# A change to a kernel

A Trainium2 kernel in raw Bass. Each change is traced through the code before it is run; then its result is given, and at the end why.

## The inputs

The reference program's inputs, by name, type and shape:

~~~text
x: float32 [32, 256, 64]
adj: float32 [256, 256]
L0_gnn_weight: float32 [320, 64]
L0_gnn_bias: float32 [64]
L1_gnn_Wh: float32 [8, 64, 128]
L1_gnn_bh: float32 [8, 128]
L1_gnn_W_out: float32 [1024, 64]
L1_gnn_b_out: float32 [64]
~~~

## The kernel

This version passes the check below. Parts that the changes do not touch are left out, as marked.

~~~python
import concourse.bass as bass
from concourse import mybir
from contextlib import ExitStack
P = 128
NEG_INF = 1e16
SLOPE = 0.01
EPS = 1e-5
MIX = "mix"
SLOTS = [0, 1, 2, 3, 4, 5, MIX, 6, 7]
LAG = dict(y=0, y_hi=0, y_lo=0, scores=0, values=1, weighted=1, mask=1, masked=2, shifted=1, transposed=2,
           exp=2, applied=3, reciprocal=3, normalised=3, part_hi=4, part_lo=3, back=4, back_sb=5,
           projected=5, biased=5, leaky=6, out_hi=6, out_lo=5, out=6)
def graph_block(nc, x, adj, l0_w, l0_b, wh, bh, w_out, b_out, out):
    F32 = mybir.dt.float32
    F32R = mybir.dt.float32r
    ALU = mybir.AluOpType
    ACT = mybir.ActivationFunctionType
    AX = mybir.AxisListType
    B, N, K = x.shape
    HEADS, _, D = wh.shape
    T = N // P
    NM = l0_w.shape[0] // K
    CB = 8
    CHUNKS = B // CB
    PAIRS = CB // 2
    BK = CB * K
    ctx = ExitStack()
    with ctx:
        def sb(name, shape, dt=F32):
            return ctx.enter_context(nc.sbuf_tensor(name, shape, dt))
        def sem(name):
            return ctx.enter_context(nc.semaphore(name))
        bank = [ctx.enter_context(nc.psum_tensor(f"bank{i}", [P, 512], F32)) for i in range(8)]
        ident = sb("ident", [P, P])
# ... lines 35 to 42 left out
        head_wt = sb("head_wt", [D, HEADS, 2, K])
        head_b_rows = sb("head_b_rows", [HEADS, D])
        head_b = sb("head_b", [D, HEADS])
        head_hi = sb("head_hi", [P, HEADS, D], F32R)
        head_lo = sb("head_lo", [P, HEADS, D], F32R)
        gram = sb("gram", [P, HEADS, P], F32R)
        out_w = sb("out_w", [P, HEADS, K])
        out_parts = sb("out_parts", [P, HEADS, 2, K], F32R)
        out_b = sb("out_b", [P, K])
# ... lines 52 to 76 left out
        pz = sb("pz", [P, 3, T, K])
        y = sb("y", [P, 2, N], F32R)
        pz_parts = sb("pz_parts", [P, 2, T, 2, K], F32R)
        pzt = sb("pzt", [P, 2, N], F32R)
        cat_raw = sb("cat_raw", [D, 2, N])
        cat = sb("cat", [D, 2, N])
        cat_hi = sb("cat_hi", [D, 2, N], F32R)
        cat_lo = sb("cat_lo", [D, 2, N], F32R)
        m_parts = sb("m_parts", [K, 2, N])
        m_ht = sb("m_ht", [K, N])
        m_hv = sb("m_hv", [P, T, K + 1])
        m_o = sb("m_o", [P, T, K])
        m_l = sb("m_l", [P, T, K])
        Y, HV, SC, ST, AV, CT, WO, ZT = bank
# ... lines 91 to 115 left out
        s_wt_sb = sem("head_weights_t_in_sbuf")
        s_w_hi = sem("head_weights_high")
        s_w_lo = sem("head_weights_low")
        s_gram = sem("gram_done")
        s_gram_hi = sem("gram_high")
        s_gram_lo = sem("gram_low")
# ... lines 122 to 128 left out
        a_av = sem("applied")
        a_rs = sem("reciprocal")
        a_pz = sem("normalised")
        h_y = sem("head_y_done")
        h_y_hi = sem("head_y_high")
        h_y_lo = sem("head_y_low")
        h_pz_hi = sem("head_normalised_high")
        h_pz_lo = sem("head_normalised_low")
        h_zt = sem("head_normalised_transposed")
        h_zt_sb = sem("head_normalised_t_in_sbuf")
        h_ct = sem("head_projected")
        h_cat = sem("head_projected_with_bias")
        h_lk = sem("head_leaky")
        h_cat_hi = sem("head_leaky_high")
        h_cat_lo = sem("head_leaky_low")
        h_wo = sem("head_projected_out")
        m_read = sem("mix_projection_read_out")
        m_ht_sb = sem("mix_ht_in_sbuf")
        m_tr = sem("mix_values_transposed")
        m_hv_sb = sem("mix_values_in_sbuf")
        m_bias = sem("mix_output_with_bias")
# ... lines 150 to 152 left out
        s_apart = sem("apart")
        MIX_AT = SLOTS.index(MIX)
        class Slot:
# ... lines 156 to 169 left out
            def at_or_later(self, n):
                return type(self.g) is not int or self.n >= n
            def after(self, heads):
                return type(self.g) is not int or self.heads > heads
            def head_before(self, k):
                at = self.at
                while k:
                    at -= 1
                    if SLOTS[at] != MIX:
                        k -= 1
                return slot_at(self.r, at)
        def slot_at(b, at):
            while at < 0:
                at += len(SLOTS)
                b = b - 1
            return Slot(b, at)
        def at_stage(b, p, stage):
            s = slot_at(b, p - LAG[stage])
            return s if s.exists else None
        def head_at(b, p, stage):
            s = at_stage(b, p, stage)
            return None if s is None or s.is_mix else s
        def mix_at(b, p, stage):
            s = at_stage(b, p, stage)
            return s if s is not None and s.is_mix else None
        def last_in_tile(b, p, stage):
            for back in (3, 6):
                s = slot_at(b, p - LAG[stage] - back)
                if s.exists:
                    return s
        def rounds(engine, body):
            body(0)
            body(1)
            with nc.Fori(2, B, engines=[engine]) as b:
                body(b)
            body(B)
            body(B + 1)
        def apart(eng):
            eng.sem_inc(s_apart, 1)
        block = ctx.enter_context(nc.Block())
        @block.sync
        def _(sp):
            xv = x.rearrange("b (p t) k -> p b (t k)", t=T)
            xd = xs[:, :, :, :].rearrange("p b t k -> p b (t k)")
            sp.dma_start(adj_raw[:, :, :], adj.rearrange("(p t) m -> p t m", t=T)).then_inc(s_ld_adj, 16)
            for c in range(CHUNKS):
                sp.dma_start(xd[:, c * CB:(c + 1) * CB, :], xv[:, c * CB:(c + 1) * CB, :]).then_inc(s_ld_x[c], 16)
            ov = out.rearrange("b (p t) k -> p b (t k)", t=T)
            def store(g):
                sp.wait_ge(m_y, g + 1)
                sp.dma_start(ov[:, bass.ds(g, 1), :], xd[:, bass.ds(g, 1), :]).then_inc(s_out, 16)
            with nc.Fori(0, B, engines=[mybir.EngineType.SP]) as g:
                store(g)
            sp.wait_ge(s_out, 16 * B)
        @block.gpsimd
        def _(pool):
# ... lines 226 to 251 left out
            def shift(b, p):
                s = at_stage(b, p, "shifted")
                if s is None:
                    return
                pool.wait_ge(a_nv, s.n)
                apart(pool)
                for t in range(T):
                    here = nv[:, s.at % 3, t, :]
                    last = pool.tensor_scalar(here, here, -1.0, nmax[:, s.at % 3, t:t + 1], ALU.mult, ALU.add)
                last.then_inc(a_dd, 1)
            def product_low(b, p):
                s = at_stage(b, p, "part_lo")
                if s is None:
                    return
                if s.is_mix:
                    pool.wait_ge(a_pz, s.n)
                    apart(pool)
                    pool.tensor_tensor(m_o[:, :, :], pz[:, s.at % 3, :, :],
                                       out_b[:, :].unsqueeze(1).broadcast_to([P, T, K]), ALU.add).then_inc(m_bias, 1)
                    return
                pool.wait_ge(h_pz_hi, s.heads)
                apart(pool)
                pool.tensor_tensor(pz_parts[:, s.kind % 2, :, 1, :], pz[:, s.at % 3, :, :],
                                   pz_parts[:, s.kind % 2, :, 0, :].bitcast(F32), ALU.subtract).then_inc(h_pz_lo, 1)
            def out_low(b, p):
                s = at_stage(b, p, "out_lo")
                if s is None:
                    return
                if s.is_mix:
                    pool.wait_ge(m_lk, s.mixes)
                    apart(pool)
                    here = xs[:, bass.ds(s.g, 1), :, :].rearrange("p b t k -> p (b t) k")
                    pool.tensor_tensor(here, m_l[:, :, :], here, ALU.add).then_inc(m_y, 1)
                    return
                pool.wait_ge(h_cat_hi, s.heads)
                if s.after(2):
                    pool.wait_ge(h_wo, s.heads - 2)
                apart(pool)
                pool.tensor_tensor(cat_lo[:, s.kind % 2, :], cat[:, s.kind % 2, :],
                                   cat_hi[:, s.kind % 2, :].bitcast(F32), ALU.subtract).then_inc(h_cat_lo, 1)
            def attend(b):
                for p in range(len(SLOTS)):
                    shift(b, p)
                    product_low(b, p)
                    out_low(b, p)
            rounds(mybir.EngineType.Pool, attend)
        @block.scalar
        def _(act):
            def ln_act(n):
                act.wait_ge(s_ln, 4 * n + 2)
                act.activation(sq[:, :, :, :], hn[:, n % 2, :, :, :], ACT.Square).then_inc(s_ln_sq, 1)
                act.wait_ge(s_ln, 4 * n + 3)
                act.activation(ln_std[:, :], ln_var[:, :], ACT.Sqrt, scale=1.0 / K, bias=eps[:, :]).then_inc(s_ln_std, 1)
            def adj_copy():
                act.wait_ge(s_adj_tp, 1)
                act.activation(adj_t[:, :, :].rearrange("p t n -> p (t n)"), bank[0][:, :], ACT.Copy).then_inc(s_adj_t, 1)
# ... lines 308 to 324 left out
            for c in range(CHUNKS):
                conv_act(c)
                if c + 2 < CHUNKS:
                    ln_act(c + 2)
            act.activation(head_hi[:, :, :], head_w[:, :, :], ACT.Copy).then_inc(s_w_hi, 1)
            act.activation(out_parts[:, :, 0, :], out_w[:, :, :], ACT.Copy).then_inc(s_w_hi, 1)
            act.wait_ge(s_wt, 1)
            for r in range(2):
                act.activation(head_wt[:, :, r, :], bank[0][:, :].rearrange("d (h k) -> d h k", h=HEADS),
                               ACT.Copy).then_inc(s_wt_sb, 1)
            act.activation(head_b[:, :], bank[1][:, 0:HEADS], ACT.Copy).then_inc(s_wt_sb, 1)
            for i in range(2):
                act.wait_ge(s_gram, i + 1)
                act.activation(gram[:, 4 * i:4 * i + 4, :].rearrange("p h k -> p (h k)"), bank[2 + i][:, :],
                               ACT.Copy).then_inc(s_gram_hi, 1)
            def doubled(c):
                act.wait_ge(s_hn, CHUNKS + T * (c + 1))
                if c >= 2:
                    act.wait_ge(s_xt, PAIRS * (c - 1))
                zc = z[:, c * CB:(c + 1) * CB, :, 0:K].rearrange("p b t k -> p t b k")
                for r in range(2):
                    act.activation(z_two[c % 2][:, :, :, r, :], zc, ACT.Copy).then_inc(s_two, 1)
# ... lines 347 to 350 left out
            for i in range(B // 2):
                act.wait_ge(s_xt, i + 1)
                act.activation(zt_hi[:, 2 * i:2 * i + 2, :].rearrange("k b n -> k (b n)"), bank[i % 2][:, :],
                               ACT.Copy).then_inc(s_xt_hi, 1)
                if i % PAIRS == PAIRS - 1 and i // PAIRS + 2 < CHUNKS:
                    ln_act(CHUNKS + i // PAIRS + 2)
                    doubled(i // PAIRS + 2)
            def y_high(b, p):
                s = at_stage(b, p, "y_hi")
                if s is None:
                    return
                if s.is_mix:
                    act.wait_ge(h_wo, (s.g + 1) * HEADS)
                    for r in range(2):
                        last = act.activation(m_parts[:, r, :], WO[r * K:(r + 1) * K, 0:N], ACT.Copy)
                    last.then_inc(m_read, 1)
                    return
                act.wait_ge(h_y, s.heads)
                if s.after(2):
                    act.wait_ge(a_sc, s.head_before(2).n)
                act.activation(y[:, s.kind % 2, :], Y[:, 0:N], ACT.Copy).then_inc(h_y_hi, 1)
            def values(b, p):
                s = mix_at(b, p, "values")
                if s is not None:
                    act.wait_ge(m_tr, s.mixes)
                    act.activation(m_hv[:, :, 0:K], HV[:, 0:T * K].rearrange("p (t k) -> p t k", t=T),
                                   ACT.Copy).then_inc(m_hv_sb, 1)
            def exponentials(b, p):
                s = at_stage(b, p, "exp")
                if s is None:
                    return
                act.wait_ge(a_st, s.n)
                before = last_in_tile(b, p, "exp")
                if before is not None:
                    act.wait_ge(a_av, before.n)
                act.activation(pt[:, s.at % 3, :, :].rearrange("p t n -> p (t n)"), ST[:, :], ACT.Exp).then_inc(a_pt, 1)
            def normalise(b, p):
                s = at_stage(b, p, "normalised")
                if s is None:
                    return
                act.wait_ge(a_rs, s.n)
                before = last_in_tile(b, p, "normalised")
                if before is not None:
                    act.wait_ge(m_bias if before.is_mix else h_pz_lo, before.mixes if before.is_mix else before.heads)
                for t in range(T):
                    last = act.activation(pz[:, s.at % 3, t, :], AV[:, t * (K + 1):t * (K + 1) + K], ACT.Copy,
                                          scale=rs[:, s.at % 3, t:t + 1])
                last.then_inc(a_pz, 1)
            def product_high(b, p):
                s = head_at(b, p, "part_hi")
                if s is None:
                    return
                act.wait_ge(a_pz, s.n)
                if s.after(2):
                    act.wait_ge(h_zt, s.heads - 2)
                act.activation(pz_parts[:, s.kind % 2, :, 0, :], pz[:, s.at % 3, :, :], ACT.Copy).then_inc(h_pz_hi, 1)
            def back_to_sbuf(b, p):
                s = head_at(b, p, "back_sb")
                if s is None:
                    return
                act.wait_ge(h_zt, s.heads)
                if s.after(2):
                    act.wait_ge(h_ct, s.heads - 2)
                act.activation(pzt[:, s.kind % 2, :], ZT[:, 0:N], ACT.Copy).then_inc(h_zt_sb, 1)
            def add_bias(b, p):
                s = head_at(b, p, "biased")
                if s is None:
                    return
                act.wait_ge(h_ct, s.heads)
                if s.after(2):
                    act.wait_ge(h_lk, s.heads - 2)
                act.activation(cat_raw[:, s.kind % 2, :], CT[:, 0:N], ACT.Identity, bias=head_b[:, s.kind:s.kind + 1])\
                   .then_inc(h_cat, 1)
            def out_high(b, p):
                s = head_at(b, p, "out_hi")
                if s is None:
                    return
                act.wait_ge(h_lk, s.heads)
                if s.after(2):
                    act.wait_ge(h_wo, s.heads - 2)
                act.activation(cat_hi[:, s.kind % 2, :], cat[:, s.kind % 2, :], ACT.Copy).then_inc(h_cat_hi, 1)
            def attend(b):
                for p in range(len(SLOTS)):
                    back_to_sbuf(b, p)
                    values(b, p)
                    product_high(b, p)
                    y_high(b, p)
                    out_high(b, p)
                    normalise(b, p)
                    exponentials(b, p)
                    add_bias(b, p)
            rounds(mybir.EngineType.Activation, attend)
        @block.vector
        def _(dve):
# ... lines 445 to 462 left out
                def wide(a):
                    return a[:, :].unsqueeze(2).broadcast_to([P, CB * T, K])
# ... lines 465 to 482 left out
            def first_norm(c):
                dve.wait_ge(s_ld_x[c], 16)
                if c >= 2:
                    dve.wait_ge(s_pt, 2 * (c - 1))
                layernorm(c, c)
            first_norm(0)
            first_norm(1)
            for c in range(CHUNKS):
                for t in range(T):
                    dve.wait_ge(s_cm, 3 * T * c + 2 * T + t + 1)
                    dve.wait_ge(s_xb, c + 1)
                    dve.tensor_tensor(xs[:, c * CB:(c + 1) * CB, t, :],
                                      bank[6 + t][:, :].rearrange("p (b k) -> p b k", b=CB),
                                      xb[:, c % 2, :, t, :], ALU.add).then_inc(s_x1, 1)
                if c + 2 < CHUNKS:
                    first_norm(c + 2)
            dve.wait_ge(s_w_hi, 2)
            dve.tensor_tensor(head_lo[:, :, :], head_w[:, :, :], head_hi[:, :, :].bitcast(F32), ALU.subtract).then_inc(s_w_lo, 1)
            dve.tensor_tensor(out_parts[:, :, 1, :], out_w[:, :, :], out_parts[:, :, 0, :].bitcast(F32), ALU.subtract).then_inc(s_w_lo, 1)
            for i in range(2):
                dve.wait_ge(s_gram_hi, i + 1)
                part = gram[K:P, 4 * i:4 * i + 4, :].rearrange("p h k -> p (h k)")
                dve.tensor_tensor(part, bank[2 + i][K:P, :], part.bitcast(F32), ALU.subtract).then_inc(s_gram_lo, 1)
            def low_parts(c):
                for i in range(c * PAIRS, (c + 1) * PAIRS):
                    dve.wait_ge(s_xt_hi, i + 1)
                    dve.tensor_tensor(zt_lo[:, 2 * i:2 * i + 2, :].rearrange("k b n -> k (b n)"), bank[i % 2][:, :],
                                      zt_hi[:, 2 * i:2 * i + 2, :].bitcast(F32).rearrange("k b n -> k (b n)"),
                                      ALU.subtract).then_inc(s_xt_lo, 1)
# ... lines 512 to 517 left out
            def weigh(b, p):
                s = at_stage(b, p, "weighted")
                if s is not None:
                    dve.wait_ge(a_sc, s.n)
                    dve.tensor_tensor(u[:, s.at % 3, :, :].rearrange("p t n -> p (t n)"), SC[:, :],
                                      neg_adj[:, :, :].rearrange("p t n -> p (t n)"), ALU.mult).then_inc(a_u, 1)
            def mask(b, p):
                s = at_stage(b, p, "mask")
                if s is not None:
                    dve.wait_ge(a_u, s.n)
                    if s.at_or_later(2):
                        dve.wait_ge(a_nv, s.n - 1)
                    dve.tensor_scalar(msk[:, :, :].rearrange("p t n -> p (t n)"),
                                      u[:, s.at % 3, :, :].rearrange("p t n -> p (t n)"), 0.0, NEG_INF,
                                      ALU.is_equal, ALU.mult).then_inc(a_msk, 1)
            def masked(b, p):
                s = at_stage(b, p, "masked")
                if s is None:
                    return
                dve.wait_ge(a_msk, s.n)
                before = last_in_tile(b, p, "masked")
                if before is not None:
                    dve.wait_ge(a_st, before.n)
                apart(dve)
                for t in range(T):
                    last = dve.tensor_tensor_reduce(nv[:, s.at % 3, t, :], msk[:, t, :], u[:, s.at % 3, t, :], 1.0, 3e38,
                                                    ALU.add, ALU.min, nmax[:, s.at % 3, t:t + 1])
                last.then_inc(a_nv, 1)
            def y_low(b, p):
                s = at_stage(b, p, "y_lo")
                if s is None:
                    return
                if s.is_mix:
                    dve.wait_ge(m_read, s.mixes)
                    dve.tensor_tensor(m_ht[:, :], m_parts[:, 0, :], m_parts[:, 1, :], ALU.add).then_inc(m_ht_sb, 1)
                    return
                dve.wait_ge(h_y_hi, s.heads)
                low = y[K:P, s.kind % 2, :]
                dve.tensor_tensor(low, Y[K:P, 0:N], low.bitcast(F32), ALU.subtract).then_inc(h_y_lo, 1)
            def reciprocal(b, p):
                s = at_stage(b, p, "reciprocal")
                if s is None:
                    return
                dve.wait_ge(a_av, s.n)
                before = last_in_tile(b, p, "reciprocal")
                if before is not None:
                    dve.wait_ge(a_pz, before.n)
                dve.reciprocal(rs[:, s.at % 3, :], AV[:, K:T * (K + 1):K + 1]).then_inc(a_rs, 1)
            def leaky(b, p):
                s = at_stage(b, p, "leaky")
                if s is None:
                    return
                if s.is_mix:
                    dve.wait_ge(m_bias, s.mixes)
                    dve.scalar_tensor_tensor(m_l[:, :, :], m_o[:, :, :], SLOPE, m_o[:, :, :],
                                             ALU.mult, ALU.max).then_inc(m_lk, 1)
                    return
                dve.wait_ge(h_cat, s.heads)
                if s.after(2):
                    dve.wait_ge(h_cat_lo, s.heads - 2)
                dve.scalar_tensor_tensor(cat[:, s.kind % 2, :], cat_raw[:, s.kind % 2, :], SLOPE,
                                         cat_raw[:, s.kind % 2, :], ALU.mult, ALU.max).then_inc(h_lk, 1)
            def attend(b):
                for p in range(len(SLOTS)):
                    masked(b, p)
                    weigh(b, p)
                    leaky(b, p)
                    mask(b, p)
                    reciprocal(b, p)
                    y_low(b, p)
            rounds(mybir.EngineType.DVE, attend)
        @block.tensor
        def _(pe):
# ... lines 591 to 634 left out
            for h in range(HEADS):
                pe.transpose(bank[0][:, h * K:(h + 1) * K], head_w[0:K, h, :], ident[0:K, 0:K])
            pe.transpose(bank[1][:, 0:HEADS], head_b_rows[:, :], ident[0:HEADS, 0:HEADS]).then_inc(s_wt, 1)
            pe.wait_ge(s_wt_sb, 3)
            for i in range(2):
                for h in range(4 * i, 4 * i + 4):
                    two = head_wt[:, h, :, :].rearrange("d r k -> d (r k)")
                    last = pe.matmul(bank[2 + i][:, (h % 4) * P:(h % 4 + 1) * P], two, two, start=True, stop=True)
                last.then_inc(s_gram, 1)
# ... lines 644 to 655 left out
            pe.wait_ge(s_gram_lo, 2)
            pe.wait_ge(s_w_lo, 2)
            pe.wait_ge(s_negadj, 1)
            def weights_y(b, p):
                s = head_at(b, p, "y")
                if s is None:
                    return
                if s.after(1):
                    pe.wait_ge(h_y_lo, s.heads - 1)
                for i, part in enumerate((zt_hi, zt_lo)):
                    last = pe.matmul(Y[:, 0:N], gram[:, s.kind, :], part[:, bass.ds(s.g, 1), :].rearrange("k b n -> k (b n)"),
                                     start=(i == 0), stop=(i == 1))
                last.then_inc(h_y, 1)
            def scores(b, p):
                s = at_stage(b, p, "scores")
                if s is None:
                    return
                pe.wait_ge(m_ht_sb if s.is_mix else h_y_lo, s.mixes if s.is_mix else s.heads)
                if s.at_or_later(2):
                    pe.wait_ge(a_u, s.n - 1)
                if s.is_mix:
                    apart(pe)
                    for t in range(T):
                        last = pe.matmul(SC[:, t * N:(t + 1) * N], m_ht[:, t * P:(t + 1) * P], m_ht[:, :],
                                         start=True, stop=True)
                    last.then_inc(a_sc, 1)
                    for t in range(T):
                        last = pe.transpose(HV[:, t * K:(t + 1) * K], m_ht[:, t * P:(t + 1) * P], ident[0:K, 0:K])
                    last.then_inc(m_tr, 1)
                    return
                for t in range(T):
                    for i, part in enumerate((zt_hi, zt_lo)):
                        last = pe.matmul(SC[:, t * N:(t + 1) * N], y[:, s.kind % 2, t * P:(t + 1) * P],
                                         part[:, bass.ds(s.g, 1), :].rearrange("k b n -> k (b n)"),
                                         start=(i == 0), stop=(i == 1))
                last.then_inc(a_sc, 1)
            def transpose(b, p):
                s = at_stage(b, p, "transposed")
                if s is None:
                    return
                pe.wait_ge(a_dd, s.n)
                if s.at_or_later(2):
                    pe.wait_ge(a_pt, s.n - 1)
                for col in range(T):
                    for t in range(T):
                        last = pe.transpose(ST[:, col * N + t * P:col * N + (t + 1) * P],
                                            nv[:, s.at % 3, t, col * P:(col + 1) * P], ident[:, :])
                last.then_inc(a_st, 1)
            def apply(b, p):
                s = at_stage(b, p, "applied")
                if s is None:
                    return
                pe.wait_ge(a_pt, s.n)
                if s.is_mix:
                    pe.wait_ge(m_hv_sb, s.mixes)
                if s.at_or_later(2):
                    pe.wait_ge(a_pz, s.n - 1)
                for t in range(T):
                    for m in range(T):
                        val = m_hv[:, m, :] if s.is_mix else z[:, bass.ds(s.g, 1), m, :].rearrange("p b k -> p (b k)")
                        last = pe.matmul(AV[:, t * (K + 1):(t + 1) * (K + 1)], pt[:, s.at % 3, m, t * P:(t + 1) * P],
                                         val, start=(m == 0), stop=(m == T - 1))
                last.then_inc(a_av, 1)
            def transpose_back(b, p):
                s = head_at(b, p, "back")
                if s is None:
                    return
                pe.wait_ge(h_pz_lo, s.heads)
                if s.after(1):
                    pe.wait_ge(h_zt_sb, s.heads - 1)
                for t in range(T):
                    last = pe.transpose(ZT[:, t * P:(t + 1) * P],
                                        pz_parts[:, s.kind % 2, t, :, :].bitcast(F32).rearrange("p r k -> p (r k)"),
                                        ident[:, :])
                last.then_inc(h_zt, 1)
            def project(b, p):
                s = head_at(b, p, "projected")
                if s is None:
                    return
                pe.wait_ge(h_zt_sb, s.heads)
                if s.after(1):
                    pe.wait_ge(h_cat, s.heads - 1)
                for i, part in enumerate((head_hi, head_lo)):
                    last = pe.matmul(CT[:, 0:N], part[:, s.kind, :], pzt[:, s.kind % 2, :], start=(i == 0), stop=(i == 1))
                last.then_inc(h_ct, 1)
            def project_out(b, p):
                s = head_at(b, p, "out")
                if s is None:
                    return
                pe.wait_ge(h_cat_lo, s.heads)
                if s.kind == 0 and s.after(1):
                    pe.wait_ge(m_read, s.g)
                two = out_parts[:, s.kind, :, :].rearrange("d r k -> d (r k)")
                for i, part in enumerate((cat_hi, cat_lo)):
                    last = pe.matmul(WO[:, 0:N], two, part[:, s.kind % 2, :], start=(s.kind == 0 and i == 0),
                                     stop=(s.kind == HEADS - 1 and i == 1), skip_group_check=True)
                last.then_inc(h_wo, 1)
            def attend(b):
                for p in range(len(SLOTS)):
                    weights_y(b, p)
                    apply(b, p)
                    project(b, p)
                    transpose(b, p)
                    transpose_back(b, p)
                    scores(b, p)
                    project_out(b, p)
            rounds(mybir.EngineType.PE, attend)
_INS = ["x", "adj", "L0_gnn_weight", "L0_gnn_bias", "L1_gnn_Wh", "L1_gnn_bh", "L1_gnn_W_out", "L1_gnn_b_out"]
_OUTS = [((32, 256, 64), "float32")]
def kernel(**inputs):
# ... lines 766 to 771 left out
    for name in _INS:
        a = _np.ascontiguousarray(inputs[name])
        arrays[f"in_{name}_dram"] = a
        args.append(nc.dram_tensor(f"in_{name}_dram", a.shape, _mybir.dt.from_np(a.dtype), kind="ExternalInput").ap())
    for i, (shape, dtype) in enumerate(_OUTS):
        dt = _mybir.dt.from_np(_np.dtype(dtype))
        args.append(nc.dram_tensor(f"out_{i}_dram", shape, dt, kind="ExternalOutput").ap())
# ... lines 779 to 783 left out
~~~

## The check

Each version is built for the chip and then run in the instruction-level simulator with its race detector on. The run must end, and the outputs must be finite and agree with the reference within bounds. A version can fail by a data race, a semaphore race, a deadlock, NaN or inf, wrong values, a read of memory that it has not written, or a refusal by the build. The simulator fills memory that was never written with NaN and refuses most reads of bytes that still belong to an earlier tile.

## Change 1, to the kernel above

~~~diff
--- before.py
+++ after.py
@@ -6,10 +6,10 @@
 SLOPE = 0.01
 EPS = 1e-5
 MIX = "mix"
-SLOTS = [0, 1, 2, 3, 4, 5, MIX, 6, 7]
-LAG = dict(y=0, y_hi=0, y_lo=0, scores=0, values=1, weighted=1, mask=1, masked=2, shifted=1, transposed=2,
-           exp=2, applied=3, reciprocal=3, normalised=3, part_hi=4, part_lo=3, back=4, back_sb=5,
-           projected=5, biased=5, leaky=6, out_hi=6, out_lo=5, out=6)
+SLOTS = [0, 1, 2, 3, 4, 5, 6, 7, MIX]
+LAG = dict(y=0, y_hi=0, read=-1, y_lo=0, scores=1, values=2, weighted=1, mask=2, masked=2, shifted=0,
+           transposed=3, exp=3, applied=4, reciprocal=4, normalised=4, mix_bias=2, back=4, part_hi=5,
+           part_lo=6, projected=7, biased=6, leaky=6, mix_leaky=6, residual=5, out=8)
 def graph_block(nc, x, adj, l0_w, l0_b, wh, bh, w_out, b_out, out):
     F32 = mybir.dt.float32
     F32R = mybir.dt.float32r
@@ -42,12 +42,11 @@
         head_w = sb("head_w", [P, HEADS, D])
         head_wt = sb("head_wt", [D, HEADS, 2, K])
         head_b_rows = sb("head_b_rows", [HEADS, D])
-        head_b = sb("head_b", [D, HEADS])
+        head_b = sb("head_b", [D, 2, HEADS])
         head_hi = sb("head_hi", [P, HEADS, D], F32R)
         head_lo = sb("head_lo", [P, HEADS, D], F32R)
-        gram = sb("gram", [P, HEADS, P], F32R)
+        gram = sb("gram", [P, HEADS, K], F32R)
         out_w = sb("out_w", [P, HEADS, K])
-        out_parts = sb("out_parts", [P, HEADS, 2, K], F32R)
         out_b = sb("out_b", [P, K])
         eps = sb("eps", [P, 1])
         xs = sb("xs", [P, B, T, K])
@@ -74,17 +73,14 @@
         nmax = sb("nmax", [P, 3, T])
         pt = sb("pt", [P, 3, T, N])
         rs = sb("rs", [P, 3, T])
-        pz = sb("pz", [P, 3, T, K])
+        pz = sb("pz", [P, 2, T, 2, K])
         y = sb("y", [P, 2, N], F32R)
-        pz_parts = sb("pz_parts", [P, 2, T, 2, K], F32R)
         pzt = sb("pzt", [P, 2, N], F32R)
-        cat_raw = sb("cat_raw", [D, 2, N])
+        cat_raw = sb("cat_raw", [D, 2, 2, N])
         cat = sb("cat", [D, 2, N])
-        cat_hi = sb("cat_hi", [D, 2, N], F32R)
-        cat_lo = sb("cat_lo", [D, 2, N], F32R)
-        m_parts = sb("m_parts", [K, 2, N])
         m_ht = sb("m_ht", [K, N])
         m_hv = sb("m_hv", [P, T, K + 1])
+        m_pz = sb("m_pz", [P, T, K])
         m_o = sb("m_o", [P, T, K])
         m_l = sb("m_l", [P, T, K])
         Y, HV, SC, ST, AV, CT, WO, ZT = bank
@@ -129,20 +125,16 @@
         a_av = sem("applied")
         a_rs = sem("reciprocal")
         a_pz = sem("normalised")
-        h_y = sem("head_y_done")
+        p_y = sem("pair_y_done")
+        p_zt = sem("pair_normalised_transposed")
         h_y_hi = sem("head_y_high")
         h_y_lo = sem("head_y_low")
-        h_pz_hi = sem("head_normalised_high")
-        h_pz_lo = sem("head_normalised_low")
-        h_zt = sem("head_normalised_transposed")
-        h_zt_sb = sem("head_normalised_t_in_sbuf")
+        h_pzt_hi = sem("head_normalised_t_high")
+        h_pzt_lo = sem("head_normalised_t_low")
         h_ct = sem("head_projected")
         h_cat = sem("head_projected_with_bias")
         h_lk = sem("head_leaky")
-        h_cat_hi = sem("head_leaky_high")
-        h_cat_lo = sem("head_leaky_low")
         h_wo = sem("head_projected_out")
-        m_read = sem("mix_projection_read_out")
         m_ht_sb = sem("mix_ht_in_sbuf")
         m_tr = sem("mix_values_transposed")
         m_hv_sb = sem("mix_values_in_sbuf")
@@ -167,6 +159,12 @@
                 self.mixes = self.g + 1
                 if not self.is_mix:
                     self.heads = self.g * HEADS + (self.kind + 1)
+                    self.pairs = self.g * (HEADS // 2) + (self.kind // 2 + 1)
+                    self.half = self.kind // 2 % 2
+                    self.odd = self.kind % 2
+                    self.rows = slice(self.odd * K, (self.odd + 1) * K)
+                    self.other_rows = slice((1 - self.odd) * K, (2 - self.odd) * K)
+                    self.columns = slice(self.half * N, (self.half + 1) * N)
             def at_or_later(self, n):
                 return type(self.g) is not int or self.n >= n
             def after(self, heads):
@@ -182,6 +180,9 @@
             while at < 0:
                 at += len(SLOTS)
                 b = b - 1
+            while at >= len(SLOTS):
+                at -= len(SLOTS)
+                b = b + 1
             return Slot(b, at)
         def at_stage(b, p, stage):
             s = slot_at(b, p - LAG[stage])
@@ -259,41 +260,36 @@
                     here = nv[:, s.at % 3, t, :]
                     last = pool.tensor_scalar(here, here, -1.0, nmax[:, s.at % 3, t:t + 1], ALU.mult, ALU.add)
                 last.then_inc(a_dd, 1)
-            def product_low(b, p):
-                s = at_stage(b, p, "part_lo")
-                if s is None:
-                    return
-                if s.is_mix:
+            def mix_bias(b, p):
+                s = mix_at(b, p, "mix_bias")
+                if s is not None:
                     pool.wait_ge(a_pz, s.n)
                     apart(pool)
-                    pool.tensor_tensor(m_o[:, :, :], pz[:, s.at % 3, :, :],
-                                       out_b[:, :].unsqueeze(1).broadcast_to([P, T, K]), ALU.add).then_inc(m_bias, 1)
-                    return
-                pool.wait_ge(h_pz_hi, s.heads)
+                    pool.tensor_tensor(m_o[:, :, :], m_pz[:, :, :], out_b[:, :].unsqueeze(1).broadcast_to([P, T, K]),
+                                       ALU.add).then_inc(m_bias, 1)
+            def leaky(b, p):
+                s = head_at(b, p, "leaky")
+                if s is None:
+                    return
+                pool.wait_ge(h_cat, s.heads)
+                if s.after(2):
+                    pool.wait_ge(h_wo, s.heads - 2)
                 apart(pool)
-                pool.tensor_tensor(pz_parts[:, s.kind % 2, :, 1, :], pz[:, s.at % 3, :, :],
-                                   pz_parts[:, s.kind % 2, :, 0, :].bitcast(F32), ALU.subtract).then_inc(h_pz_lo, 1)
-            def out_low(b, p):
-                s = at_stage(b, p, "out_lo")
-                if s is None:
-                    return
-                if s.is_mix:
+                pool.tensor_tensor(cat[:, s.odd, :], cat_raw[:, s.odd, 0, :], cat_raw[:, s.odd, 1, :],
+                                   ALU.subtract).then_inc(h_lk, 1)
+            def residual(b, p):
+                s = mix_at(b, p, "residual")
+                if s is not None:
                     pool.wait_ge(m_lk, s.mixes)
                     apart(pool)
                     here = xs[:, bass.ds(s.g, 1), :, :].rearrange("p b t k -> p (b t) k")
                     pool.tensor_tensor(here, m_l[:, :, :], here, ALU.add).then_inc(m_y, 1)
-                    return
-                pool.wait_ge(h_cat_hi, s.heads)
-                if s.after(2):
-                    pool.wait_ge(h_wo, s.heads - 2)
-                apart(pool)
-                pool.tensor_tensor(cat_lo[:, s.kind % 2, :], cat[:, s.kind % 2, :],
-                                   cat_hi[:, s.kind % 2, :].bitcast(F32), ALU.subtract).then_inc(h_cat_lo, 1)
             def attend(b):
                 for p in range(len(SLOTS)):
+                    leaky(b, p)
+                    mix_bias(b, p)
+                    residual(b, p)
                     shift(b, p)
-                    product_low(b, p)
-                    out_low(b, p)
             rounds(mybir.EngineType.Pool, attend)
         @block.scalar
         def _(act):
@@ -327,16 +323,14 @@
                 if c + 2 < CHUNKS:
                     ln_act(c + 2)
             act.activation(head_hi[:, :, :], head_w[:, :, :], ACT.Copy).then_inc(s_w_hi, 1)
-            act.activation(out_parts[:, :, 0, :], out_w[:, :, :], ACT.Copy).then_inc(s_w_hi, 1)
             act.wait_ge(s_wt, 1)
             for r in range(2):
                 act.activation(head_wt[:, :, r, :], bank[0][:, :].rearrange("d (h k) -> d h k", h=HEADS),
                                ACT.Copy).then_inc(s_wt_sb, 1)
-            act.activation(head_b[:, :], bank[1][:, 0:HEADS], ACT.Copy).then_inc(s_wt_sb, 1)
-            for i in range(2):
-                act.wait_ge(s_gram, i + 1)
-                act.activation(gram[:, 4 * i:4 * i + 4, :].rearrange("p h k -> p (h k)"), bank[2 + i][:, :],
-                               ACT.Copy).then_inc(s_gram_hi, 1)
+            act.activation(head_b[:, 0, :], bank[1][:, 0:HEADS], ACT.Copy)
+            act.activation(head_b[:, 1, :], bank[1][:, 0:HEADS], ACT.Copy, scale=-SLOPE).then_inc(s_wt_sb, 1)
+            act.wait_ge(s_gram, 1)
+            act.activation(gram[:, :, :].rearrange("p h k -> p (h k)"), bank[2][:, :], ACT.Copy).then_inc(s_gram_hi, 1)
             def doubled(c):
                 act.wait_ge(s_hn, CHUNKS + T * (c + 1))
                 if c >= 2:
@@ -355,20 +349,19 @@
                 if i % PAIRS == PAIRS - 1 and i // PAIRS + 2 < CHUNKS:
                     ln_act(CHUNKS + i // PAIRS + 2)
                     doubled(i // PAIRS + 2)
+            def read(b, p):
+                s = mix_at(b, p, "read")
+                if s is not None:
+                    act.wait_ge(h_wo, (s.g + 1) * HEADS)
+                    act.activation(m_ht[:, :], WO[0:K, 0:N], ACT.Copy).then_inc(m_ht_sb, 1)
             def y_high(b, p):
-                s = at_stage(b, p, "y_hi")
-                if s is None:
-                    return
-                if s.is_mix:
-                    act.wait_ge(h_wo, (s.g + 1) * HEADS)
-                    for r in range(2):
-                        last = act.activation(m_parts[:, r, :], WO[r * K:(r + 1) * K, 0:N], ACT.Copy)
-                    last.then_inc(m_read, 1)
-                    return
-                act.wait_ge(h_y, s.heads)
+                s = head_at(b, p, "y_hi")
+                if s is None:
+                    return
+                act.wait_ge(p_y, s.pairs)
                 if s.after(2):
                     act.wait_ge(a_sc, s.head_before(2).n)
-                act.activation(y[:, s.kind % 2, :], Y[:, 0:N], ACT.Copy).then_inc(h_y_hi, 1)
+                act.activation(y[s.rows, s.odd, :], Y[s.rows, s.columns], ACT.Copy).then_inc(h_y_hi, 1)
             def values(b, p):
                 s = mix_at(b, p, "values")
                 if s is not None:
@@ -389,29 +382,21 @@
                 if s is None:
                     return
                 act.wait_ge(a_rs, s.n)
-                before = last_in_tile(b, p, "normalised")
-                if before is not None:
-                    act.wait_ge(m_bias if before.is_mix else h_pz_lo, before.mixes if before.is_mix else before.heads)
-                for t in range(T):
-                    last = act.activation(pz[:, s.at % 3, t, :], AV[:, t * (K + 1):t * (K + 1) + K], ACT.Copy,
+                if not s.is_mix and s.after(4):
+                    act.wait_ge(p_zt, s.pairs - 2)
+                for t in range(T):
+                    here = m_pz[:, t, :] if s.is_mix else pz[:, s.half, t, s.odd, :]
+                    last = act.activation(here, AV[:, t * (K + 1):t * (K + 1) + K], ACT.Copy,
                                           scale=rs[:, s.at % 3, t:t + 1])
                 last.then_inc(a_pz, 1)
             def product_high(b, p):
                 s = head_at(b, p, "part_hi")
                 if s is None:
                     return
-                act.wait_ge(a_pz, s.n)
-                if s.after(2):
-                    act.wait_ge(h_zt, s.heads - 2)
-                act.activation(pz_parts[:, s.kind % 2, :, 0, :], pz[:, s.at % 3, :, :], ACT.Copy).then_inc(h_pz_hi, 1)
-            def back_to_sbuf(b, p):
-                s = head_at(b, p, "back_sb")
-                if s is None:
-                    return
-                act.wait_ge(h_zt, s.heads)
+                act.wait_ge(p_zt, s.pairs)
                 if s.after(2):
                     act.wait_ge(h_ct, s.heads - 2)
-                act.activation(pzt[:, s.kind % 2, :], ZT[:, 0:N], ACT.Copy).then_inc(h_zt_sb, 1)
+                act.activation(pzt[s.rows, s.odd, :], ZT[s.rows, s.columns], ACT.Copy).then_inc(h_pzt_hi, 1)
             def add_bias(b, p):
                 s = head_at(b, p, "biased")
                 if s is None:
@@ -419,25 +404,18 @@
                 act.wait_ge(h_ct, s.heads)
                 if s.after(2):
                     act.wait_ge(h_lk, s.heads - 2)
-                act.activation(cat_raw[:, s.kind % 2, :], CT[:, 0:N], ACT.Identity, bias=head_b[:, s.kind:s.kind + 1])\
-                   .then_inc(h_cat, 1)
-            def out_high(b, p):
-                s = head_at(b, p, "out_hi")
-                if s is None:
-                    return
-                act.wait_ge(h_lk, s.heads)
-                if s.after(2):
-                    act.wait_ge(h_wo, s.heads - 2)
-                act.activation(cat_hi[:, s.kind % 2, :], cat[:, s.kind % 2, :], ACT.Copy).then_inc(h_cat_hi, 1)
+                source = CT[:, s.odd * N:(s.odd + 1) * N]
+                act.activation(cat_raw[:, s.odd, 0, :], source, ACT.Relu, bias=head_b[:, 0, s.kind:s.kind + 1])
+                act.activation(cat_raw[:, s.odd, 1, :], source, ACT.Relu, bias=head_b[:, 1, s.kind:s.kind + 1],
+                               scale=-SLOPE).then_inc(h_cat, 1)
             def attend(b):
                 for p in range(len(SLOTS)):
-                    back_to_sbuf(b, p)
+                    y_high(b, p)
                     values(b, p)
-                    product_high(b, p)
-                    y_high(b, p)
-                    out_high(b, p)
                     normalise(b, p)
                     exponentials(b, p)
+                    read(b, p)
+                    product_high(b, p)
                     add_bias(b, p)
             rounds(mybir.EngineType.Activation, attend)
         @block.vector
@@ -496,13 +474,11 @@
                                       xb[:, c % 2, :, t, :], ALU.add).then_inc(s_x1, 1)
                 if c + 2 < CHUNKS:
                     first_norm(c + 2)
-            dve.wait_ge(s_w_hi, 2)
+            dve.wait_ge(s_w_hi, 1)
             dve.tensor_tensor(head_lo[:, :, :], head_w[:, :, :], head_hi[:, :, :].bitcast(F32), ALU.subtract).then_inc(s_w_lo, 1)
-            dve.tensor_tensor(out_parts[:, :, 1, :], out_w[:, :, :], out_parts[:, :, 0, :].bitcast(F32), ALU.subtract).then_inc(s_w_lo, 1)
-            for i in range(2):
-                dve.wait_ge(s_gram_hi, i + 1)
-                part = gram[K:P, 4 * i:4 * i + 4, :].rearrange("p h k -> p (h k)")
-                dve.tensor_tensor(part, bank[2 + i][K:P, :], part.bitcast(F32), ALU.subtract).then_inc(s_gram_lo, 1)
+            dve.wait_ge(s_gram_hi, 1)
+            part = gram[K:P, :, :].rearrange("p h k -> p (h k)")
+            dve.tensor_tensor(part, bank[2][K:P, :], part.bitcast(F32), ALU.subtract).then_inc(s_gram_lo, 1)
             def low_parts(c):
                 for i in range(c * PAIRS, (c + 1) * PAIRS):
                     dve.wait_ge(s_xt_hi, i + 1)
@@ -544,16 +520,12 @@
                                                     ALU.add, ALU.min, nmax[:, s.at % 3, t:t + 1])
                 last.then_inc(a_nv, 1)
             def y_low(b, p):
-                s = at_stage(b, p, "y_lo")
-                if s is None:
-                    return
-                if s.is_mix:
-                    dve.wait_ge(m_read, s.mixes)
-                    dve.tensor_tensor(m_ht[:, :], m_parts[:, 0, :], m_parts[:, 1, :], ALU.add).then_inc(m_ht_sb, 1)
+                s = head_at(b, p, "y_lo")
+                if s is None:
                     return
                 dve.wait_ge(h_y_hi, s.heads)
-                low = y[K:P, s.kind % 2, :]
-                dve.tensor_tensor(low, Y[K:P, 0:N], low.bitcast(F32), ALU.subtract).then_inc(h_y_lo, 1)
+                dve.tensor_tensor(y[s.other_rows, s.odd, :], Y[s.rows, s.columns], y[s.rows, s.odd, :].bitcast(F32),
+                                  ALU.subtract).then_inc(h_y_lo, 1)
             def reciprocal(b, p):
                 s = at_stage(b, p, "reciprocal")
                 if s is None:
@@ -563,27 +535,27 @@
                 if before is not None:
                     dve.wait_ge(a_pz, before.n)
                 dve.reciprocal(rs[:, s.at % 3, :], AV[:, K:T * (K + 1):K + 1]).then_inc(a_rs, 1)
-            def leaky(b, p):
-                s = at_stage(b, p, "leaky")
-                if s is None:
-                    return
-                if s.is_mix:
+            def mix_leaky(b, p):
+                s = mix_at(b, p, "mix_leaky")
+                if s is not None:
                     dve.wait_ge(m_bias, s.mixes)
                     dve.scalar_tensor_tensor(m_l[:, :, :], m_o[:, :, :], SLOPE, m_o[:, :, :],
                                              ALU.mult, ALU.max).then_inc(m_lk, 1)
-                    return
-                dve.wait_ge(h_cat, s.heads)
-                if s.after(2):
-                    dve.wait_ge(h_cat_lo, s.heads - 2)
-                dve.scalar_tensor_tensor(cat[:, s.kind % 2, :], cat_raw[:, s.kind % 2, :], SLOPE,
-                                         cat_raw[:, s.kind % 2, :], ALU.mult, ALU.max).then_inc(h_lk, 1)
+            def product_low(b, p):
+                s = head_at(b, p, "part_lo")
+                if s is None:
+                    return
+                dve.wait_ge(h_pzt_hi, s.heads)
+                dve.tensor_tensor(pzt[s.other_rows, s.odd, :], ZT[s.rows, s.columns],
+                                  pzt[s.rows, s.odd, :].bitcast(F32), ALU.subtract).then_inc(h_pzt_lo, 1)
             def attend(b):
                 for p in range(len(SLOTS)):
+                    mask(b, p)
+                    mix_leaky(b, p)
+                    product_low(b, p)
+                    reciprocal(b, p)
                     masked(b, p)
                     weigh(b, p)
-                    leaky(b, p)
-                    mask(b, p)
-                    reciprocal(b, p)
                     y_low(b, p)
             rounds(mybir.EngineType.DVE, attend)
         @block.tensor
@@ -636,11 +608,10 @@
                 pe.transpose(bank[0][:, h * K:(h + 1) * K], head_w[0:K, h, :], ident[0:K, 0:K])
             pe.transpose(bank[1][:, 0:HEADS], head_b_rows[:, :], ident[0:HEADS, 0:HEADS]).then_inc(s_wt, 1)
             pe.wait_ge(s_wt_sb, 3)
-            for i in range(2):
-                for h in range(4 * i, 4 * i + 4):
-                    two = head_wt[:, h, :, :].rearrange("d r k -> d (r k)")
-                    last = pe.matmul(bank[2 + i][:, (h % 4) * P:(h % 4 + 1) * P], two, two, start=True, stop=True)
-                last.then_inc(s_gram, 1)
+            for h in range(HEADS):
+                two = head_wt[:, h, :, :].rearrange("d r k -> d (r k)")
+                last = pe.matmul(bank[2][:, h * K:(h + 1) * K], two, head_wt[:, h, 0, :], start=True, stop=True)
+            last.then_inc(s_gram, 1)
             for i in range(B // 2):
                 c = i // PAIRS
                 pe.wait_ge(s_two, 2 * (c + 1))
@@ -653,19 +624,20 @@
                                             z_two[c % 2][:, t, g, :, :].rearrange("p r k -> p (r k)"), ident[:, :])
                 last.then_inc(s_xt, 1)
             pe.wait_ge(s_xt_lo, B // 2)
-            pe.wait_ge(s_gram_lo, 2)
-            pe.wait_ge(s_w_lo, 2)
+            pe.wait_ge(s_gram_lo, 1)
+            pe.wait_ge(s_w_lo, 1)
             pe.wait_ge(s_negadj, 1)
             def weights_y(b, p):
                 s = head_at(b, p, "y")
-                if s is None:
-                    return
-                if s.after(1):
-                    pe.wait_ge(h_y_lo, s.heads - 1)
+                if s is None or s.odd:
+                    return
+                if s.after(4):
+                    pe.wait_ge(h_y_lo, s.heads - 3)
+                two = gram[:, s.kind:s.kind + 2, :].rearrange("k h m -> k (h m)")
                 for i, part in enumerate((zt_hi, zt_lo)):
-                    last = pe.matmul(Y[:, 0:N], gram[:, s.kind, :], part[:, bass.ds(s.g, 1), :].rearrange("k b n -> k (b n)"),
+                    last = pe.matmul(Y[:, s.columns], two, part[:, bass.ds(s.g, 1), :].rearrange("k b n -> k (b n)"),
                                      start=(i == 0), stop=(i == 1))
-                last.then_inc(h_y, 1)
+                last.then_inc(p_y, 1)
             def scores(b, p):
                 s = at_stage(b, p, "scores")
                 if s is None:
@@ -685,7 +657,7 @@
                     return
                 for t in range(T):
                     for i, part in enumerate((zt_hi, zt_lo)):
-                        last = pe.matmul(SC[:, t * N:(t + 1) * N], y[:, s.kind % 2, t * P:(t + 1) * P],
+                        last = pe.matmul(SC[:, t * N:(t + 1) * N], y[:, s.odd, t * P:(t + 1) * P],
                                          part[:, bass.ds(s.g, 1), :].rearrange("k b n -> k (b n)"),
                                          start=(i == 0), stop=(i == 1))
                 last.then_inc(a_sc, 1)
@@ -718,47 +690,44 @@
                 last.then_inc(a_av, 1)
             def transpose_back(b, p):
                 s = head_at(b, p, "back")
-                if s is None:
-                    return
-                pe.wait_ge(h_pz_lo, s.heads)
-                if s.after(1):
-                    pe.wait_ge(h_zt_sb, s.heads - 1)
-                for t in range(T):
-                    last = pe.transpose(ZT[:, t * P:(t + 1) * P],
-                                        pz_parts[:, s.kind % 2, t, :, :].bitcast(F32).rearrange("p r k -> p (r k)"),
-                                        ident[:, :])
-                last.then_inc(h_zt, 1)
+                if s is None or not s.odd:
+                    return
+                pe.wait_ge(a_pz, s.n)
+                if s.after(4):
+                    pe.wait_ge(h_pzt_lo, s.heads - 4)
+                for t in range(T):
+                    last = pe.transpose(ZT[:, s.half * N + t * P:s.half * N + (t + 1) * P],
+                                        pz[:, s.half, t, :, :].rearrange("p h k -> p (h k)"), ident[:, :])
+                last.then_inc(p_zt, 1)
             def project(b, p):
                 s = head_at(b, p, "projected")
                 if s is None:
                     return
-                pe.wait_ge(h_zt_sb, s.heads)
-                if s.after(1):
-                    pe.wait_ge(h_cat, s.heads - 1)
+                pe.wait_ge(h_pzt_lo, s.heads)
+                if s.after(2):
+                    pe.wait_ge(h_cat, s.heads - 2)
                 for i, part in enumerate((head_hi, head_lo)):
-                    last = pe.matmul(CT[:, 0:N], part[:, s.kind, :], pzt[:, s.kind % 2, :], start=(i == 0), stop=(i == 1))
+                    last = pe.matmul(CT[:, s.odd * N:(s.odd + 1) * N], part[:, s.kind, :], pzt[:, s.odd, :],
+                                     start=(i == 0), stop=(i == 1))
                 last.then_inc(h_ct, 1)
             def project_out(b, p):
                 s = head_at(b, p, "out")
                 if s is None:
                     return
-                pe.wait_ge(h_cat_lo, s.heads)
+                pe.wait_ge(h_lk, s.heads)
                 if s.kind == 0 and s.after(1):
-                    pe.wait_ge(m_read, s.g)
-                two = out_parts[:, s.kind, :, :].rearrange("d r k -> d (r k)")
-                for i, part in enumerate((cat_hi, cat_lo)):
-                    last = pe.matmul(WO[:, 0:N], two, part[:, s.kind % 2, :], start=(s.kind == 0 and i == 0),
-                                     stop=(s.kind == HEADS - 1 and i == 1), skip_group_check=True)
-                last.then_inc(h_wo, 1)
+                    pe.wait_ge(m_ht_sb, s.g)
+                pe.matmul(WO[0:K, 0:N], out_w[:, s.kind, :], cat[:, s.odd, :], start=(s.kind == 0),
+                          stop=(s.kind == HEADS - 1), skip_group_check=True).then_inc(h_wo, 1)
             def attend(b):
                 for p in range(len(SLOTS)):
                     weights_y(b, p)
+                    project(b, p)
                     apply(b, p)
-                    project(b, p)
                     transpose(b, p)
-                    transpose_back(b, p)
                     scores(b, p)
                     project_out(b, p)
+                    transpose_back(b, p)
             rounds(mybir.EngineType.PE, attend)
 _INS = ["x", "adj", "L0_gnn_weight", "L0_gnn_bias", "L1_gnn_Wh", "L1_gnn_bh", "L1_gnn_W_out", "L1_gnn_b_out"]
 _OUTS = [((32, 256, 64), "float32")]
~~~

### Trace

1. The diff in order.
 - `SLOTS` puts MIX last (index 8). `LAG` is rewritten, with `read=-1`, `shifted=0`, `scores=1`, `out=8`.
 - Buffers: `head_b` [D,2,HEADS], `gram` [P,HEADS,K], `pz` [P,2,T,2,K], `cat_raw` [D,2,2,N], new `m_pz`. `out_parts`, `pz_parts`, `cat_hi`, `cat_lo` and `m_parts` go.
 - Semaphores: `p_y`, `p_zt`, `h_pzt_hi`, `h_pzt_lo` are new; `m_read` and others go.
 - Slot gains `pairs`, `half`, `odd`, `rows`, `other_rows`, `columns`. `slot_at` also wraps forward.
 - Pool: `mix_bias`, `leaky`, `residual`, `shift`.
 - ACT: head_b twice, gram once, `read`, paired `y_high`, `normalise`, `product_high`, two Relus.
 - DVE: `product_low`, `mix_leaky`, `y_low` across partitions, new waits of 1.
 - PE: gram in bank 2, paired `weights_y` and `transpose_back`, halves of CT, fp32 `project_out`.

2. Setup counts. `s_wt_sb`: two head_wt copies plus the second head_b copy make 3, as PE waits. `s_w_hi` gets 1 and DVE waits 1; `s_w_lo` 1, `s_gram` 1, `s_gram_hi` 1, `s_gram_lo` 1 all match. The gram output is 8*64 = 512 fp32, exactly one bank. Its stationary operand is [D,128] and its moving operand [D,64], giving [128,64] per head. The first head_b copy has no increment, but ACT is strict FIFO and the next copy increments.

3. Who loads `out_w` before PE reads it? ACT formerly read it directly after the `head_hi` copy with no wait between, so any ACT wait for it lies before `s_w_hi`. PE waits `s_w_lo`, which follows `s_w_hi`. The load itself is in lines left out.

4. Values. `gram[:, kind:kind+2, :]` gives 128 stationary columns, so the even head lands in Y rows 0:64 and the odd one in 64:128. `y_high` writes `y[rows]`, `y_low` writes the remainder into `other_rows`. zt holds both copies of z, so contraction sums high and low for either parity. `pzt` works the same way against the duplicated head weights. Relu(x+b) - Relu(-0.01x-0.01b) equals leaky, and `head_b[:,1]` is -0.01b. `cat` and `out_w` are both F32.

5. Operand legality. Start partitions are 0 and 64. `y_low` and `product_low` each have one PSUM input and one SBUF input, within the limit of one PSUM tensor. Pool's `leaky` reads only SBUF. Y, ZT and CT halves are 256 columns, starting at byte 0 or 1024, inside a bank.

6. Mix bookkeeping. Old code implies mix in round r has g = r-1. `read` for round r falls at p=7 and waits h_wo >= 8r. Head 7 of round r-1 is out at 7+8=15, that is round r, p=6. Head 0 of round r is out at p=8 and waits `m_ht_sb >= r`, met by that read. At p=8 `read` looks at slot 0 of b+1, a head, so it returns None. For g=0 the wait is skipped by `after(1)`. Round B: mix at 8, `mix_leaky` at round B+1, p=5, `residual` at p=4 on Pool; both fit. The formula for `n` is left out.

7. Does `shifted=0` on Pool deadlock? Pool position s waits for `masked` at DVE position s+2, so Pool simply trails. PE `transpose` of s is at s+3. Before shift(s), Pool runs leaky(s-6), needing add_bias at ACT position s, needing project at PE s+1, needing product_low at DVE s, needing product_high at ACT s-1. All precede PE s+3. leaky(s-6) also needs out(s-8) at PE s. No cycle.

8. Pair edges. product_high for even e at ACT e+5 waits `p_zt` of its pair, from transpose_back of e+1 at PE e+5, last there. That waits a_pz(e+1), from normalise at ACT e+5, which comes before product_high. Before it on PE e+5 stand scores(e+4), fed by y_low at DVE e+4, and out(e-3), fed by Pool position e+3. Pool e+3 needs ACT e+3 and earlier shifts, the last being shift(e+2), from DVE e+4. It closes. add_bias(s) at ACT s+6 needs project at PE s+7, which stands second after weights_y(s+7); that needs only y_low of at most s+4. It closes too.

9. Buffer reuse, by numbers. Kind 4: weights_y waits h_y_lo >= 5-3 = 2, freeing half 0 from heads 0 and 1. transpose_back for kind 5 waits h_pzt_lo >= 2. normalise for kind 4 waits p_zt >= 1. `y`, `pzt`, `cat_raw`, `cat` and CT use heads-2, the same parity.

10. `m_pz` lost its explicit WAR wait. mix_bias(g) is at Pool mix+2, ahead of shift(mix g+1); a_dd then leads through a_st, a_pt, a_av and a_rs to normalise(g+1). `m_o`: residual(g), after m_lk, precedes mix_bias(g+1) on Pool. `m_l`: m_bias(g+1) follows residual(g). `m_ht`: scores of mix g precede the h_wo that read(g+1) awaits. All are ordered.

11. Tail tile reuse. Mix of round B uses tile 2, as did mix of round B-1, and `last_in_tile` gives None. The new scores sit on PE at round B+1, p=0. The old transpose (round B, p=2) and apply (p=3) are earlier on PE, where matmuls complete in order, so a_sc covers `nv` and `pt`. `rs` is covered by a_pz n-1 in apply.

12. Bank sharing. weights_y(2) writes Y columns 256:512, with no wait on h_y_lo of head 1, whose readers use columns 0:256. Bytes are disjoint but bank and quadrants are shared; CT and ZT are alike. The Trainium skill's PSUM page makes simultaneous access a collision. In time: DVE runs weigh(0), after scores(0), before y_low(1), while PE starts weights_y(2) right after scores(0) and the two short matmuls tend to end while weigh runs. No semaphore forbids overlap with y_high(1) or, later, with add_bias on CT. So a byte-level detector finds nothing, while a bank-level one would report it.

13. Accumulation in the shared banks: each group's start and stop matmuls are adjacent on PE, so another half's start cannot clear a live group.

14. Weighing: counts, values, reuse and the lag cycle all close. The riskiest access is weights_y into the other half of Y. Its bytes are protected by `pe.wait_ge(h_y_lo, s.heads - 3)`, but the bank is not. The forecast is a pass, with a bank conflict the main alternative.

Verdict before the run: it passes the check (chance of passing: 66 in 100).

### Result

The version failed with a data race.

~~~text
PsumBankConflict: PSUM bank conflict (core 0): PE WRITE(bank0) and the earlier Activation READ(bank0) both use PSUM bank 0, partitions 64-95, and nothing orders them: the earlier instruction is Activation instruction #73 and engine PE is only synchronized with Activation instructions through #72.
Prior Instruction I-539 : ACT Activation wait:S[pair_y_done]>=1 out=[dt.float32r@y_set+33024:[[512, 64], [1, 256]]] in=[dt.float32@bank0_set+32768:[[512, 64], [1, 256]], 0, 1, 0] func=ActivationFunctionType.Copy  update:S[head_y_high]++1
Current Instruction I-2114 :  PE Matmult out=[dt.float32@bank0_set+256:[[512, 128], [1, 256]]] in=[dt.float32r@zt_hi_set:[[8192, 128], [1, 256]], dt.float32r@gram_set+128:[[512, 128], [1, 128]]] start_tensor_calc=True stop_tensor_calc=False tile_size=(128, 128) tile_position=(0, 0) 
~~~

## Trying a fix

Step 12 found this: Activation #73 is `y_high(1)`, reading bank 0 rows 64-127, and I-2114 is `weights_y(2)`, writing columns 256:512. `weights_y` must await both heads of the previous pair; `project` needs the previous head. ZT is already ordered through `a_pz` and `a_rs`.

~~~diff
--- before.py
+++ after.py
@@ -632,6 +632,6 @@
                 if s is None or s.odd:
                     return
-                if s.after(4):
-                    pe.wait_ge(h_y_lo, s.heads - 3)
+                if s.after(1):
+                    pe.wait_ge(h_y_lo, s.heads - 1)
                 two = gram[:, s.kind:s.kind + 2, :].rearrange("k h m -> k (h m)")
                 for i, part in enumerate((zt_hi, zt_lo)):
@@ -705,6 +705,6 @@
                     return
                 pe.wait_ge(h_pzt_lo, s.heads)
-                if s.after(2):
-                    pe.wait_ge(h_cat, s.heads - 2)
+                if s.after(1):
+                    pe.wait_ge(h_cat, s.heads - 1)
                 for i, part in enumerate((head_hi, head_lo)):
                     last = pe.matmul(CT[:, s.odd * N:(s.odd + 1) * N], part[:, s.kind, :], pzt[:, s.odd, :],
~~~

For kind 2 the wait becomes `h_y_lo >= 2`, so `y_high(1)` and `y_low(1)` precede the write. For slot e it needs DVE e-1, which needs PE only through e-1. The `h_cat` wait of `project(s)` at PE s+7 needs ACT s+5, which needs PE through s+5 and `project(s-1)` at s+6. No cycle appears. The remaining risk is a hidden fault in another bank or in the values. Chance of passing: 86 in 100.

The patched version passed the check.

The pass confirms both waits together as clear of the detector; neither ran alone, so the `h_cat` hunk is not proven needed, and the patched version was not run on a chip. The patch cures the fault in Y. It gives up overlapping one half's matmuls with another engine's reads of the other half, for Y and CT; the paired matmuls stay. ZT needs no edit, since its order comes through other waits.

## Why change 1 failed

Engines are kept apart per PSUM bank and quadrant, not per byte, by the Trainium skill's PSUM page. Before the change, `pe.wait_ge(h_y_lo, s.heads - 1)` and `pe.wait_ge(h_cat, s.heads - 1)` put each write after the previous head's reads. The change's `if s.after(4):` skips the wait for kind 2, so PE knows only of `y_high(0)`, through `scores(0)`. On a chip, by that page, accesses that meet in time raise `PSUM_COLLISION` and corrupt the read. Whether these meet was not run.

The trace in hindsight. Step 12 found the exact pair: "No semaphore forbids overlap with y_high(1)". It then leaned on timing ("tend to end while weigh runs") and left open whether the detector works by bytes or banks. Step 14 forecast a pass although "the bank is not" protected. The PSUM page's rule goes by bank and quadrant, so the absence of a wait decided the case. Step 9 accepted the half-wise waits as reuse guards, which they are only for bytes.

Step 12 also named `add_bias` on CT rightly. Of the banks it calls alike in being shared, ZT is ordered: `transpose_back` waits `a_pz`, whose `normalise` follows `reciprocal`, and DVE runs `product_low` of the previous pair's odd head before that. For CT, `project` of head 2 is ordered only through `product_high(2)`, just ahead of `add_bias(1)` on ACT, so by the code a second conflict stood there, though no run showed it. The patched version closes it with `h_cat` at `s.heads - 1`.

To carry over. When a change splits one PSUM bank into halves and relaxes the writer's wait to match its own half, check that every other engine's access to the other half, in the quadrants that the write touches, is still ordered with the write. An unordered pair of two engines in the same bank and quadrant is a fault for the detector even with disjoint columns and favourable timing.
